# A change to a kernel

A Trainium2 kernel in raw Bass. Each change is traced through the code before it is run; then its result is given, and at the end why.

## The inputs

From the reference program:

~~~python
kernel_name = 'mk_macaron_d1_jaxref_r8_098fc4'
~~~

The reference program's inputs, by name, type and shape:

~~~text
L0_attn_x: float32 [1, 2048, 128]
L0_attn_W_qkv: float32 [384, 128]
L0_attn_b_qkv: float32 [384]
L0_ffn_group_centroids: float32 [8, 128]
L0_ffn_expert_centroids: float32 [32, 128]
L0_ffn_bias: float32 [32]
L0_ffn_wg: float32 [32, 128, 256]
L0_ffn_wu: float32 [32, 128, 256]
L0_ffn_wd: float32 [32, 256, 128]
L0_ffn_sg: float32 [128, 256]
L0_ffn_su: float32 [128, 256]
L0_ffn_sd: float32 [256, 128]
~~~

## The kernel

This version passes the check below. Parts that the changes do not touch are left out, as marked.

~~~python
from contextlib import ExitStack
import numpy as np
import concourse.bass as bass
from concourse import mybir
F32 = mybir.dt.float32
U32 = mybir.dt.uint32
ALU = mybir.AluOpType
ACT = mybir.ActivationFunctionType
AX = mybir.AxisListType
P = 128
D = 128
TOKENS = 2048
TILES = TOKENS // P
GT = 4
GROUPS = TILES // GT
GW = GT * P
E = 32
NG = 8
EPG = E // NG
K = 4
H = 256
HC = H // P
CAP = max(1, int(TOKENS / E * K * 1.25))
FULL = CAP // P
REST = CAP - FULL * P
ST = FULL + 1
SLOTS = E * CAP
FAR = 1 << 16
ROW = D + 2
HEADS = 16
DH = D // HEADS
HB = 4
ROPE_BASE = 10000.0
LN_EPS = 1e-5
SIZES = [P] * FULL + [REST]
FILLS = 8
XB = 8
WB = 4
C_IDENT, C_TRI, C_STRICT, C_ONES, C_BLOCK = (i * P for i in range(5))
C_HEAD = 5 * P
C_IOTA = C_HEAD + HB
C_COS = C_IOTA + E
C_SIN = C_COS + TILES * DH
C_ALL = C_SIN + TILES * DH
# ... lines 45 to 62 left out
def macaron(nc, x, consts, places, wqkv, bqkv, cents, ebias, ew, sgu, sd, out):
    x_t = x.rearrange("(t p) d -> p t d", p=P)
    out_t = out.rearrange("(t p) d -> p t d", p=P)
    with ExitStack() as ctx:
        def sb(name, shape, dt=F32):
            return ctx.enter_context(nc.sbuf_tensor(name, shape, dt))
        def sem(name):
            return ctx.enter_context(nc.semaphore(name))
        slots = [nc.dram_tensor(f"slots{f}", [SLOTS, ROW], F32, kind="Internal").ap() for f in range(2)]
        routed = [nc.dram_tensor(f"routed{f}", [TOKENS * K, D], F32, kind="Internal").ap() for f in range(2)]
        bank = [ctx.enter_context(nc.psum_tensor(f"bank{i}", [P, 512], F32)) for i in range(8)]
        cst = sb("cst", [P, C_ALL])
        plc = sb("plc", [P, TILES * K], U32)
        w_qkv = sb("w_qkv", [P, 3 * D])
# ... lines 77 to 82 left out
        w_sgu = sb("w_sgu", [P, 2 * H])
# ... lines 84 to 86 left out
        xres = sb("xres", [P, TILES * D])
# ... lines 88 to 92 left out
        xf = {k: sb(f"xf_{k}", [P, GT, D]) for k in "af"}
        xfT = {k: sb(f"xfT_{k}", [P, GW]) for k in "af"}
        rn0 = sb("rn0", [P, GT])
        rn = sb("rn", [P, GT])
        gs = sb("gs", [P, HC, GW])
        hs = sb("hs", [P, HC, GW])
# ... lines 99 to 141 left out
        qkT = [sb(f"qkT{b}", [P, 2 * P]) for b in range(2)]
        qx = sb("qx", [P, HB, P])
        pr = sb("pr", [P, HB, 4 * P])
        vp = [sb(f"vp{b}", [P, HEADS * (D + DH)]) for b in range(2)]
        oT = sb("oT", [P, P])
        kvm = sb("kvm", [P, D])
        state = sb("state", [P, D])
        ident = cst[:, C_IDENT:C_IDENT + P]
        tri = cst[:, C_TRI:C_TRI + P]
        strict = cst[:, C_STRICT:C_STRICT + P]
        ones = cst[:, C_ONES:C_ONES + P]
        block_mask = cst[:, C_BLOCK:C_BLOCK + P]
        head_mask = cst[:, C_HEAD:C_HEAD + HB]
# ... lines 155 to 166 left out
        S = {n: sem(n) for n in names}
        passed = {e: sem(f"passed_{e}") for e in ("dve", "pool", "sp")}
        AHEAD = 1
# ... lines 170 to 173 left out
        def bc(ap, axis, n):
            shape = list(ap.shape)
            shape.insert(axis, n)
            return ap.unsqueeze(axis).to_broadcast(shape)
        def expert(f, i, d):
            return XB * i + (E * f + d)
        def sent_count(f, i, d):
            return (i + (E // XB * f + d // XB + 1)) * (16 * ST)
        def xres_of(g):
            return xres[:, bass.ds(g * GW, GW)].rearrange("p (j d) -> p j d", j=GT)
        def ln_pass(f, g, second=True):
            return g if f == 0 else GROUPS + 2 * g + (1 if second else 0)
        @block.vector
        def _(dve):
            def norm(kind, n, g):
                xr = xres_of(g)
                for j in range(GT):
                    i = nc.vector.bn_stats(st[kind][:, j, :], xr[:, j, :])
                i.then_inc(S[f"stats_{kind}"], 1)
                dve.wait_ge(S[f"stats_{kind}"], n + 1)
                dve.sem_inc(passed["dve"], 1)
# ... lines 195 to 200 left out
                nc.vector.reciprocal(sq[kind][:, 0, :], ve[kind][:]).then_inc(S[f"var_inv_{kind}"], 1)
                dve.wait_ge(S[f"var_inv_{kind}"], n + 1)
                nc.vector.scalar_tensor_tensor(out=sq[kind][:, 1, :], in0=mv[kind][:, :, 1], scalar=float(D),
                                               in1=sq[kind][:, 0, :], op0=ALU.mult,
                                               op1=ALU.mult).then_inc(S[f"sq_ready_{kind}"], 1)
                dve.wait_ge(S[f"roots_{kind}"], n + 1)
                for j in range(GT):
                    nc.vector.tensor_scalar(xf[kind][:, j, :], xr[:, j, :], mv[kind][:, j, 0:1], rs[kind][:, 0, j:j + 1],
                                            ALU.subtract, ALU.mult).then_inc(S[f"xf_ready_{kind}"], 1)
            def norm_f(q, g):
                dve.wait_ge(S["xf_turned_f"], q + AHEAD)
                dve.wait_ge(S["rows_x"], q + AHEAD)
                dve.sem_inc(passed["dve"], 1)
                norm("f", q, g)
                nc.vector.tensor_scalar(rn0[:], rs["f"][:, 1, :], 1e-12, None, ALU.max).then_inc(S["norm_floor"], 1)
                dve.wait_ge(S["norm_floor"], q + 1)
                nc.vector.reciprocal(rn[:], rn0[:]).then_inc(S["norm_inv"], 1)
            def route_experts(q):
                dve.wait_ge(S["norm_inv"], q + 1)
                dve.wait_ge(S["router_out"], q + 1)
                nc.vector.tensor_tensor(sc[:], bank[6][:].rearrange("p (j e) -> p j e", j=GT)[:, :, 0:NG + E],
                                        bc(rn[:], 2, NG + E), ALU.mult).then_inc(S["scores_n"], 1)
                dve.wait_ge(S["scores_n"], q + 1)
                nc.vector.tensor_tensor(es[:], sc[:, :, NG:], bc(e_bias[:], 1, GT), ALU.add).then_inc(S["es_ready"], 1)
# ... lines 225 to 262 left out
            def route_counts(q):
                dve.wait_ge(S["v_idx"], q + 1)
                nc.vector.tensor_copy(eif[:], vi8[:, :, 0:K]).then_inc(S["v_idxf"], 1)
                dve.wait_ge(S["v_idxf"], q + 1)
                nc.vector.tensor_tensor(oh[:], bc(eif[:].rearrange("p j k -> p (j k)"), 2, E),
                                        bc(iota, 1, GT * K), ALU.is_equal).then_inc(S["hot"], 1)
                dve.wait_ge(S["hot"], q + 1)
                nc.vector.tensor_reduce(cnt[:], oh[:].rearrange("p (j k) e -> p j e k", k=K), AX.X,
                                        ALU.add).then_inc(S["count"], 1)
                dve.wait_ge(S["count"], q + 1)
                dve.wait_ge(S["seen_ready"], (GT + 1) * q + AHEAD)
                for j in range(GT):
                    nc.vector.tensor_tensor(seen[:, j + 1, :], seen[:, j, :], cnt[:, j, :],
                                            ALU.add).then_inc(S["seen_ready"], 1)
                    dve.wait_ge(S["seen_ready"], (GT + 1) * q + j + 1 + AHEAD)
            def shared_hidden(q, c):
                dve.wait_ge(S["gates_up"], HC * q + c + 1 + AHEAD)
                dve.wait_ge(S["shared_gate"], HC * q + c + 1)
                nc.vector.tensor_tensor(hs[:, c, :], gs[:, c, :], bank[7][:], ALU.mult).then_inc(S["shared_hidden"], 1)
            def route_slots(q, g):
                dve.wait_ge(S["tanh_ready"], q + 1)
                nc.vector.tensor_scalar(num[:], th[:], 1.0, None, ALU.add).then_inc(S["e_num"], 1)
                nc.vector.tensor_scalar(den[:], th[:], -1.0, 1.0, ALU.mult, ALU.add).then_inc(S["e_den"], 1)
                dve.wait_ge(S["e_den"], q + 1)
                nc.vector.reciprocal(rden[:], den[:]).then_inc(S["e_rden"], 1)
# ... lines 288 to 300 left out
                nc.vector.tensor_copy(seen[:, 0, :], seen[:, GT, :]).then_inc(S["seen_ready"], 1)
# ... lines 302 to 317 left out
            def shared_out(q, g):
                dve.wait_ge(S["shared_out"], q + 1)
                xr = xres_of(g)
                nc.vector.scalar_tensor_tensor(out=xr.rearrange("p j d -> p (j d)"), in0=bank[7][:], scalar=0.5,
                                               in1=xr.rearrange("p j d -> p (j d)"), op0=ALU.mult,
                                               op1=ALU.add).then_inc(S["base_ready"], 1)
            def feed_forward(q, g):
                norm_f(q, g)
                route_experts(q)
                route_counts(q)
                shared_hidden(q, 0)
                shared_hidden(q, 1)
                route_slots(q, g)
                shared_out(q, g)
            def experts(f):
                with dve.Fori(0, E // 2) as i:
                    for b in range(2):
                        e = E * f + 2 * i + b
                        dve.wait_ge(S["e_gate_act"], e + 1)
                        dve.wait_ge(S["e_up_out"], e + 1)
                        for c in range(HC):
                            m = nc.vector.tensor_tensor(eh[b][:, c, :], eg[:, c, :], bank[3 + c][:, 0:CAP], ALU.mult)
                        m.then_inc(S["e_hidden"], 1)
            def combine(f, g):
                n = GROUPS * f + g
                dve.wait_ge(S["yk_in"], 16 * (n + 1))
                y = yk[:, bass.ds(g * (GW * K), GW * K)].rearrange("p (j k) -> p j k", j=GT)
                nc.vector.tensor_tensor(y2[:], y[:, :, 0:2 * D], y[:, :, 2 * D:], ALU.add).then_inc(S["y_pairs"], 1)
                dve.wait_ge(S["y_pairs"], n + 1)
                nc.vector.tensor_tensor(y1[:], y2[:, :, 0:D], y2[:, :, D:], ALU.add).then_inc(S["y_sum"], 1)
                dve.wait_ge(S["y_sum"], n + 1)
                dve.wait_ge(S["base_ready"], GROUPS * (f + 1))
                xr = xres_of(g)
                nc.vector.tensor_tensor(xr, xr, y1[:], ALU.add).then_inc(S["x1_ready"], 1)
            def bias_rope(g, j):
                t = GT * g + j
                b = j % 2
                dve.wait_ge(S["qkv_out"], t + 1 + AHEAD)
                nc.vector.tensor_tensor(qkv[b][:], bank[1][:, 0:3 * D], b_qkv[:], ALU.add).then_inc(S["qkv_biased"], 1)
                dve.wait_ge(S["qkv_biased"], t + 1 + AHEAD)
                v = qkv[b][:, 0:2 * D].rearrange("p (h e) -> p h e", e=DH)
                cs = cst[:, bass.ds(t * DH + C_COS, DH)]
                sn = cst[:, bass.ds(t * DH + C_SIN, DH)]
                hf = DH // 2
                nc.vector.tensor_tensor(rc[:], v, bc(cs, 1, 2 * HEADS), ALU.mult)
                nc.vector.tensor_tensor(rr[:, :, 0:hf], v[:, :, hf:], bc(sn[:, 0:hf], 1, 2 * HEADS), ALU.mult)
                nc.vector.tensor_tensor(rr[:, :, hf:], v[:, :, 0:hf], bc(sn[:, hf:], 1, 2 * HEADS),
                                        ALU.mult).then_inc(S["rope_parts"], 1)
                dve.wait_ge(S["rope_parts"], t + 1)
                nc.vector.tensor_tensor(qk[b][:], rc[:].rearrange("p h e -> p (h e)"), rr[:].rearrange("p h e -> p (h e)"),
                                        ALU.add).then_inc(S["rope_ready"], 1)
            def attention(g, behind, ahead):
                q = g + (GROUPS - 1)
                for j in range(GT):
                    t = GT * g + j
                    b = j % 2
                    dve.wait_ge(S["qkT_ready"], t + 1 + AHEAD)
                    nc.vector.tensor_tensor(qx[:], bc(qkT[b][:, 0:P], 1, HB), bc(head_mask, 2, P),
                                            ALU.mult).then_inc(S["qx_ready"], 1)
                    for h in range(4):
                        dve.wait_ge(S["score_out"], 4 * t + h + 1)
                        nc.vector.tensor_tensor(pr[:, h, :].rearrange("p (h t) -> p h t", h=HB),
                                                bank[4 + h % 2][:].rearrange("p (h t) -> p h t", h=HB),
                                                bc(tri, 1, HB), ALU.mult).then_inc(S["masked"], 1)
                    if j + 1 < GT:
                        bias_rope(g, j + 1)
                    dve.wait_ge(S["kv_out"], t + 1)
                    nc.vector.tensor_tensor(kvm[:], bank[2][:, 0:D], block_mask, ALU.mult).then_inc(S["kv_masked"], 1)
                    dve.wait_ge(S["kv_masked"], t + 1 + AHEAD)
                    dve.wait_ge(S["state_read"], t + 1)
                    nc.vector.tensor_tensor(state[:], state[:], kvm[:], ALU.add).then_inc(S["state_ready"], 1)
                    if behind:
                        if j == 0:
                            norm_f(q, g - 1)
                        if j == 1:
                            route_experts(q)
                        if j == 2:
                            route_counts(q)
                            shared_hidden(q, 0)
                    if ahead:
                        if j == 2:
                            combine(0, g + 1)
                        if j == 3:
                            norm_a(g + 1)
                    dve.wait_ge(S["attn_out"], t + 1)
                    xj = xres[:, bass.ds(t * D, D)]
                    nc.vector.tensor_tensor(xj, xj, bank[3][:, 0:D], ALU.add).then_inc(S["x2_ready"], 1)
                if ahead:
                    bias_rope(g + 1, 0)
                if behind:
                    shared_hidden(q, 1)
                    route_slots(q, g - 1)
                    shared_out(q, g - 1)
            def norm_a(g):
                dve.wait_ge(S["x1_ready"], g + 1)
                dve.wait_ge(S["xf_turned_a"], g + AHEAD)
                dve.sem_inc(passed["dve"], 1)
                norm("a", g, g)
            for name in ("shared_hidden", "qkv_biased", "kv_masked", "masked", "x2_ready", "state_ready", "seen_ready"):
# ... lines 417 to 447 left out
            norm_a(0)
            bias_rope(0, 0)
            attention(0, False, True)
            with dve.Fori(1, GROUPS - 1) as g:
                attention(g, True, True)
            attention(GROUPS - 1, True, False)
            dve.wait_ge(S["x2_ready"], TILES + AHEAD)
            feed_forward(2 * GROUPS - 1, GROUPS - 1)
            experts(1)
# ... lines 457 to 459 left out
        def _(act):
            def roots(kind, n):
                act.wait_ge(S[f"sq_ready_{kind}"], n + 1)
                nc.scalar.activation(rs[kind][:], sq[kind][:], ACT.Sqrt).then_inc(S[f"roots_{kind}"], 1)
            def turn_f(q):
                act.wait_ge(S["xf_turned_f"], q + 1 + AHEAD)
                act.wait_ge(S["gates_up"], HC * q + AHEAD)
                nc.scalar.activation(xfT["f"][:], bank[0][:], ACT.Copy).then_inc(S["xfT_ready_f"], 1)
            def turn_a(g):
                act.wait_ge(S["xf_turned_a"], g + 1 + AHEAD)
                act.wait_ge(S["qkv_out"], GT * g + AHEAD)
                nc.scalar.activation(xfT["a"][:], bank[0][:], ACT.Copy).then_inc(S["xfT_ready_a"], 1)
            def shared_gate(q, c):
                act.wait_ge(S["gates_up"], HC * q + c + 1 + AHEAD)
                act.wait_ge(S["shared_hidden"], HC * q + AHEAD)
                nc.scalar.activation(gs[:, c, :], bank[6][:], ACT.Silu).then_inc(S["shared_gate"], 1)
            def fill_rows(q):
                act.wait_ge(S["delta"], q + 1)
                nc.scalar.activation(th[:], dlt[:], ACT.Tanh, scale=0.5).then_inc(S["tanh_ready"], 1)
                act.wait_ge(S["rows_free"], q + AHEAD)
                for j in range(GT):
                    i = nc.scalar.activation(rows[:, j, :, 0:D], bc(xf["f"][:, j, :], 1, K), ACT.Copy)
                i.then_inc(S["rows_x"], 1)
            def feed_forward(q):
                roots("f", q)
                turn_f(q)
                shared_gate(q, 0)
                shared_gate(q, 1)
                fill_rows(q)
            def spread_values(g, j):
                act.wait_ge(S["qkv_biased"], GT * g + j + 1 + AHEAD)
                b = j % 2
                nc.scalar.activation(vp[b][:].rearrange("p (h x) -> p h x", h=HEADS)[:, :, 0:DH],
                                     qkv[b][:, 2 * D:].rearrange("p (h e) -> p h e", h=HEADS),
                                     ACT.Copy).then_inc(S["vp_ready"], 1)
            def attention(g, behind, ahead):
                q = g + (GROUPS - 1)
                for j in range(GT):
                    t = GT * g + j
                    act.wait_ge(S["qk_turned"], t + 1)
                    nc.scalar.activation(qkT[j % 2][:], bank[2][:, 0:2 * P], ACT.Copy).then_inc(S["qkT_ready"], 1)
                    spread_values(g, j)
                    if behind:
                        if j == 0:
                            roots("f", q)
                        if j >= 2:
                            shared_gate(q, j - 2)
                    if ahead and j == 3:
                        roots("a", g + 1)
                    act.wait_ge(S["oT_out"], t + 1)
                    nc.scalar.activation(oT[:], bank[3][:, 0:P], ACT.Copy).then_inc(S["oT_ready"], 1)
                    if behind and j == 0:
                        turn_f(q)
                    if ahead and j == 3:
                        turn_a(g + 1)
                if behind:
                    fill_rows(q)
# ... lines 517 to 536 left out
            def experts(f):
                turn_x(f, 0, 0)
                turn_x(f, 0, 1)
                gate(f, 0, 0)
                def step(i, d):
                    if not (isinstance(i, int) and XB * i + d + 1 >= E):
                        turn_x(f, i, d + 1)
                    gate(f, i, d)
                    scale(f, i, d - 1)
                with act.Fori(0, E // XB - 1) as i:
                    for d in range(1, XB + 1):
                        step(i, d)
                for d in range(1, XB):
                    step(E // XB - 1, d)
                scale(f, E // XB - 1, XB - 1)
            for name in ("xfT_ready_a", "xfT_ready_f", "qkT_ready", "e_scaled", "rows_x"):
                act.sem_inc(S[name], AHEAD)
            act.wait_ge(S["cen_square"], 1)
            nc.scalar.activation(cen_n[:, 1:2], cen_n[:, 0:1], ACT.Sqrt).then_inc(S["cen_root"], 1)
            with act.Fori(0, GROUPS) as g:
# ... lines 557 to 560 left out
            attention(0, False, True)
            with act.Fori(1, GROUPS - 1) as g:
                attention(g, True, True)
            attention(GROUPS - 1, True, False)
# ... lines 565 to 567 left out
        def _(pe):
            def turn(kind, n):
                for j in range(GT):
                    pe.wait_ge(S[f"xf_ready_{kind}"], GT * n + j + 1)
                    i = nc.tensor.transpose(bank[0][:, j * P:(j + 1) * P], xf[kind][:, j, :], ident)
                i.then_inc(S[f"xf_turned_{kind}"], 1)
            def router(q):
                pe.wait_ge(S["xfT_ready_f"], q + 1 + AHEAD)
                for j in range(GT):
                    i = nc.tensor.matmul(bank[6][:, j * P:(j + 1) * P], xfT["f"][:, j * P:(j + 1) * P], cenT[:],
                                         start=True, stop=True)
                i.then_inc(S["router_out"], 1)
            def gate_up_shared(q, c):
                if c == 0:
                    pe.wait_ge(S["scores_n"], q + 1)
                else:
                    pe.wait_ge(S["shared_hidden"], HC * q + c + AHEAD)
                nc.tensor.matmul(bank[6][:], w_sgu[:, c * P:(c + 1) * P], xfT["f"][:], start=True, stop=True)
                nc.tensor.matmul(bank[7][:], w_sgu[:, H + c * P:H + (c + 1) * P], xfT["f"][:], start=True,
                                 stop=True).then_inc(S["gates_up"], 1)
            def prefix(q):
                pe.wait_ge(S["seen_ready"], (GT + 1) * q + GT + AHEAD)
                pe.wait_ge(S["shared_gate"], HC * (q + 1))
                nc.tensor.matmul(bank[6][:, 0:GT * E], strict, cnt[:].rearrange("p j e -> p (j e)"), start=True, stop=False)
                nc.tensor.matmul(bank[6][:, 0:GT * E], ones, seen[:, 0:GT, :].rearrange("p j e -> p (j e)"),
                                 start=False, stop=True).then_inc(S["prefix_out"], 1)
            def down_shared(q):
                pe.wait_ge(S["shared_hidden"], HC * (q + 1) + AHEAD)
# ... lines 596 to 600 left out
            def feed_forward(q):
                turn("f", q)
                router(q)
                gate_up_shared(q, 0)
                gate_up_shared(q, 1)
                prefix(q)
                down_shared(q)
# ... lines 608 to 637 left out
            def experts(f):
                turn_x(f, 0, 0)
                turn_x(f, 0, 1)
                gate_up(f, 0, 0)
                def step(i, d):
                    if not (isinstance(i, int) and XB * i + d + 1 >= E):
                        turn_x(f, i, d + 1)
                    gate_up(f, i, d)
                    down(f, i, d - 1)
                with pe.Fori(0, E // XB - 1) as i:
                    for d in range(1, XB + 1):
                        step(i, d)
                for d in range(1, XB):
                    step(E // XB - 1, d)
                down(f, E // XB - 1, XB - 1)
            def project(g, j):
                pe.wait_ge(S["xfT_ready_a"], g + 1 + AHEAD)
                pe.wait_ge(S["qkv_biased"], GT * g + j + AHEAD)
                nc.tensor.matmul(bank[1][:, 0:3 * D], xfT["a"][:, j * P:(j + 1) * P], w_qkv[:], start=True,
                                 stop=True).then_inc(S["qkv_out"], 1)
            def attention(g, behind, ahead):
                q = g + (GROUPS - 1)
                for j in range(GT):
                    t = GT * g + j
                    b = j % 2
                    pe.wait_ge(S["rope_ready"], t + 1)
                    pe.wait_ge(S["kv_masked"], t + AHEAD)
                    nc.tensor.transpose(bank[2][:, 0:P], qk[b][:, 0:D], ident)
                    nc.tensor.transpose(bank[2][:, P:2 * P], qk[b][:, D:], ident).then_inc(S["qk_turned"], 1)
                    if j + 1 < GT:
                        project(g, j + 1)
                    pe.wait_ge(S["qkT_ready"], t + 1 + AHEAD)
                    nc.tensor.matmul(bank[2][:, 0:D], qk[b][:, D:], qkv[b][:, 2 * D:], start=True,
                                     stop=True).then_inc(S["kv_out"], 1)
                    pe.wait_ge(S["qx_ready"], t + 1)
                    for h in range(4):
                        pe.wait_ge(S["masked"], 4 * t + max(h - 1, 0) + AHEAD)
                        nc.tensor.matmul(bank[4 + h % 2][:], qkT[b][32 * h:32 * h + 32, P:2 * P],
                                         qx[32 * h:32 * h + 32, :, :].rearrange("p h t -> p (h t)"), start=True,
                                         stop=True).then_inc(S["score_out"], 1)
                    if behind:
                        if j == 1:
                            router(q)
                        if j >= 2:
                            gate_up_shared(q, j - 2)
                    pe.wait_ge(S["x2_ready"], t + AHEAD)
                    pe.wait_ge(S["state_ready"], t + AHEAD)
                    nc.tensor.matmul(bank[3][:, 0:P], state[:], qkT[b][:, 0:P], start=True,
                                     stop=False).then_inc(S["state_read"], 1)
                    pe.wait_ge(S["vp_ready"], t + 1)
                    for h in range(HEADS):
                        if h % HB == 0:
                            pe.wait_ge(S["masked"], 4 * t + h // HB + 1 + AHEAD)
                        i = nc.tensor.matmul(bank[3][:, 0:P], vp[b][:, h * D:(h + 1) * D],
                                             pr[:, h // HB, (h % HB) * P:(h % HB + 1) * P],
                                             start=False, stop=(h == HEADS - 1))
                    i.then_inc(S["oT_out"], 1)
                    if behind and j == 0:
                        pe.wait_ge(S["xfT_ready_a"], g + 1 + AHEAD)
                        turn("f", q)
                    if ahead and j == 3:
                        if behind:
                            pe.wait_ge(S["xfT_ready_f"], q + 1 + AHEAD)
                        turn("a", g + 1)
                    pe.wait_ge(S["oT_ready"], t + 1)
                    nc.tensor.transpose(bank[3][:, 0:P], oT[:], ident).then_inc(S["attn_out"], 1)
                if ahead:
                    project(g + 1, 0)
                if behind:
                    prefix(q)
                    down_shared(q)
# ... lines 709 to 718 left out
            pe.wait_ge(S["base_ready"], GROUPS)
            experts(0)
            pe.wait_ge(S["e_scaled"], E + AHEAD)
            turn("a", 0)
            project(0, 0)
            attention(0, False, True)
            with pe.Fori(1, GROUPS - 1) as g:
                attention(g, True, True)
            attention(GROUPS - 1, True, False)
            feed_forward(2 * GROUPS - 1)
            pe.wait_ge(S["base_ready"], 2 * GROUPS)
# ... lines 730 to 845 left out
def kernel(L0_attn_x, L0_attn_W_qkv, L0_attn_b_qkv, L0_ffn_group_centroids, L0_ffn_expert_centroids, L0_ffn_bias,
# ... lines 847 to 866 left out
    args = {k: nc.dram_tensor(k, v.shape, mybir.dt.from_np(v.dtype), kind="ExternalInput").ap() for k, v in ins.items()}
    args["out"] = nc.dram_tensor("out", (TOKENS, D), F32, kind="ExternalOutput").ap()
# ... lines 869 to 872 left out
~~~

## The check

Each version is built for the chip and then run in the instruction-level simulator with its race detector on. The run must end, and the outputs must be finite and agree with the reference within bounds. A version can fail by a data race, a semaphore race, a deadlock, NaN or inf, wrong values, a read of memory that it has not written, or a refusal by the build. The simulator fills memory that was never written with NaN and refuses most reads of bytes that still belong to an earlier tile.

## Change 1, to the kernel above

~~~diff
--- before.py
+++ after.py
@@ -141,7 +141,7 @@
         qk = [sb(f"qk{b}", [P, 2 * D]) for b in range(2)]
         qkT = [sb(f"qkT{b}", [P, 2 * P]) for b in range(2)]
         qx = sb("qx", [P, HB, P])
-        pr = sb("pr", [P, HB, 4 * P])
+        pr = [sb(f"pr{b}", [P, HB, 4 * P]) for b in range(2)]
         vp = [sb(f"vp{b}", [P, HEADS * (D + DH)]) for b in range(2)]
         oT = sb("oT", [P, P])
         kvm = sb("kvm", [P, D])
@@ -183,9 +183,11 @@
             return xres[:, bass.ds(g * GW, GW)].rearrange("p (j d) -> p j d", j=GT)
         def ln_pass(f, g, second=True):
             return g if f == 0 else GROUPS + 2 * g + (1 if second else 0)
+        def is_tile(g, j):
+            return not isinstance(g, int) or 0 <= GT * g + j < TILES
         @block.vector
         def _(dve):
-            def norm(kind, n, g):
+            def norm_stats(kind, n, g):
                 xr = xres_of(g)
                 for j in range(GT):
                     i = nc.vector.bn_stats(st[kind][:, j, :], xr[:, j, :])
@@ -203,18 +205,22 @@
                 nc.vector.scalar_tensor_tensor(out=sq[kind][:, 1, :], in0=mv[kind][:, :, 1], scalar=float(D),
                                                in1=sq[kind][:, 0, :], op0=ALU.mult,
                                                op1=ALU.mult).then_inc(S[f"sq_ready_{kind}"], 1)
+            def norm_apply(kind, n, g):
+                xr = xres_of(g)
                 dve.wait_ge(S[f"roots_{kind}"], n + 1)
                 for j in range(GT):
                     nc.vector.tensor_scalar(xf[kind][:, j, :], xr[:, j, :], mv[kind][:, j, 0:1], rs[kind][:, 0, j:j + 1],
                                             ALU.subtract, ALU.mult).then_inc(S[f"xf_ready_{kind}"], 1)
-            def norm_f(q, g):
+            def apply_f(q, g):
                 dve.wait_ge(S["xf_turned_f"], q + AHEAD)
                 dve.wait_ge(S["rows_x"], q + AHEAD)
-                dve.sem_inc(passed["dve"], 1)
-                norm("f", q, g)
+                norm_apply("f", q, g)
                 nc.vector.tensor_scalar(rn0[:], rs["f"][:, 1, :], 1e-12, None, ALU.max).then_inc(S["norm_floor"], 1)
                 dve.wait_ge(S["norm_floor"], q + 1)
                 nc.vector.reciprocal(rn[:], rn0[:]).then_inc(S["norm_inv"], 1)
+            def apply_a(g):
+                dve.wait_ge(S["xf_turned_a"], g + AHEAD)
+                norm_apply("a", g, g)
             def route_experts(q):
                 dve.wait_ge(S["norm_inv"], q + 1)
                 dve.wait_ge(S["router_out"], q + 1)
@@ -278,7 +284,7 @@
             def shared_hidden(q, c):
                 dve.wait_ge(S["gates_up"], HC * q + c + 1 + AHEAD)
                 dve.wait_ge(S["shared_gate"], HC * q + c + 1)
-                nc.vector.tensor_tensor(hs[:, c, :], gs[:, c, :], bank[7][:], ALU.mult).then_inc(S["shared_hidden"], 1)
+                nc.vector.tensor_tensor(hs[:, c, :], gs[:, c, :], bank[0][:], ALU.mult).then_inc(S["shared_hidden"], 1)
             def route_slots(q, g):
                 dve.wait_ge(S["tanh_ready"], q + 1)
                 nc.vector.tensor_scalar(num[:], th[:], 1.0, None, ALU.add).then_inc(S["e_num"], 1)
@@ -322,7 +328,10 @@
                                                in1=xr.rearrange("p j d -> p (j d)"), op0=ALU.mult,
                                                op1=ALU.add).then_inc(S["base_ready"], 1)
             def feed_forward(q, g):
-                norm_f(q, g)
+                dve.wait_ge(S["base_ready"], q + AHEAD)
+                dve.sem_inc(passed["dve"], 1)
+                norm_stats("f", q, g)
+                apply_f(q, g)
                 route_experts(q)
                 route_counts(q)
                 shared_hidden(q, 0)
@@ -346,13 +355,15 @@
                 dve.wait_ge(S["y_pairs"], n + 1)
                 nc.vector.tensor_tensor(y1[:], y2[:, :, 0:D], y2[:, :, D:], ALU.add).then_inc(S["y_sum"], 1)
                 dve.wait_ge(S["y_sum"], n + 1)
-                dve.wait_ge(S["base_ready"], GROUPS * (f + 1))
+                dve.wait_ge(S["base_ready"], GROUPS * (f + 1) + AHEAD)
                 xr = xres_of(g)
                 nc.vector.tensor_tensor(xr, xr, y1[:], ALU.add).then_inc(S["x1_ready"], 1)
             def bias_rope(g, j):
                 t = GT * g + j
                 b = j % 2
                 dve.wait_ge(S["qkv_out"], t + 1 + AHEAD)
+                if is_tile(g, j - 2):
+                    dve.wait_ge(S["vp_ready"], t - 1)
                 nc.vector.tensor_tensor(qkv[b][:], bank[1][:, 0:3 * D], b_qkv[:], ALU.add).then_inc(S["qkv_biased"], 1)
                 dve.wait_ge(S["qkv_biased"], t + 1 + AHEAD)
                 v = qkv[b][:, 0:2 * D].rearrange("p (h e) -> p h e", e=DH)
@@ -366,54 +377,74 @@
                 dve.wait_ge(S["rope_parts"], t + 1)
                 nc.vector.tensor_tensor(qk[b][:], rc[:].rearrange("p h e -> p (h e)"), rr[:].rearrange("p h e -> p (h e)"),
                                         ALU.add).then_inc(S["rope_ready"], 1)
-            def attention(g, behind, ahead):
+            def queries(g, j):
+                t = GT * g + j
+                dve.wait_ge(S["qkT_ready"], t + 1 + AHEAD)
+                nc.vector.tensor_tensor(qx[:], bc(qkT[j % 2][:, 0:P], 1, HB), bc(head_mask, 2, P),
+                                        ALU.mult).then_inc(S["qx_ready"], 1)
+            def mask(g, j, h):
+                dve.wait_ge(S["score_out"], 4 * GT * g + (4 * j + h + 1))
+                nc.vector.tensor_tensor(pr[j % 2][:, h, :].rearrange("p (h t) -> p h t", h=HB),
+                                        bank[4 + h % 2][:].rearrange("p (h t) -> p h t", h=HB),
+                                        bc(tri, 1, HB), ALU.mult).then_inc(S["masked"], 1)
+            def keep_own(g, j):
+                dve.wait_ge(S["state_ready"], GT * g + j + AHEAD)
+                dve.wait_ge(S["kv_out"], GT * g + j + 1)
+                nc.vector.tensor_tensor(kvm[:], bank[2][:, 0:D], block_mask, ALU.mult).then_inc(S["kv_masked"], 1)
+            def add_state(g, j):
+                t = GT * g + j
+                dve.wait_ge(S["kv_masked"], t + 1 + AHEAD)
+                dve.wait_ge(S["state_read"], t + 1)
+                nc.vector.tensor_tensor(state[:], state[:], kvm[:], ALU.add).then_inc(S["state_ready"], 1)
+            def add_attention(g, j):
+                t = GT * g + j
+                dve.wait_ge(S["attn_out"], t + 1)
+                xj = xres[:, bass.ds(t * D, D)]
+                nc.vector.tensor_tensor(xj, xj, bank[6][:, 0:D], ALU.add).then_inc(S["x2_ready"], 1)
+            def attention(g, j, behind, ahead):
                 q = g + (GROUPS - 1)
-                for j in range(GT):
-                    t = GT * g + j
-                    b = j % 2
-                    dve.wait_ge(S["qkT_ready"], t + 1 + AHEAD)
-                    nc.vector.tensor_tensor(qx[:], bc(qkT[b][:, 0:P], 1, HB), bc(head_mask, 2, P),
-                                            ALU.mult).then_inc(S["qx_ready"], 1)
-                    for h in range(4):
-                        dve.wait_ge(S["score_out"], 4 * t + h + 1)
-                        nc.vector.tensor_tensor(pr[:, h, :].rearrange("p (h t) -> p h t", h=HB),
-                                                bank[4 + h % 2][:].rearrange("p (h t) -> p h t", h=HB),
-                                                bc(tri, 1, HB), ALU.mult).then_inc(S["masked"], 1)
-                    if j + 1 < GT:
-                        bias_rope(g, j + 1)
-                    dve.wait_ge(S["kv_out"], t + 1)
-                    nc.vector.tensor_tensor(kvm[:], bank[2][:, 0:D], block_mask, ALU.mult).then_inc(S["kv_masked"], 1)
-                    dve.wait_ge(S["kv_masked"], t + 1 + AHEAD)
-                    dve.wait_ge(S["state_read"], t + 1)
-                    nc.vector.tensor_tensor(state[:], state[:], kvm[:], ALU.add).then_inc(S["state_ready"], 1)
+                if is_tile(g, j + 1):
+                    queries(g, j + 1)
+                if is_tile(g, j + 2):
+                    bias_rope(g, j + 2)
+                if is_tile(g, j):
+                    add_state(g, j)
+                if is_tile(g, j + 1):
+                    mask(g, j + 1, 0)
+                if is_tile(g, j - 1):
+                    add_attention(g, j - 1)
+                if is_tile(g, j + 1):
+                    mask(g, j + 1, 1)
+                    keep_own(g, j + 1)
+                if j == 0:
+                    if ahead:
+                        dve.wait_ge(S["x1_ready"], g + 2)
+                        dve.sem_inc(passed["dve"], 1)
+                        norm_stats("a", g + 1, g + 1)
                     if behind:
-                        if j == 0:
-                            norm_f(q, g - 1)
-                        if j == 1:
-                            route_experts(q)
-                        if j == 2:
-                            route_counts(q)
-                            shared_hidden(q, 0)
+                        dve.wait_ge(S["x2_ready"], GT * g + AHEAD)
+                        dve.sem_inc(passed["dve"], 1)
+                        norm_stats("f", q, g - 1)
                     if ahead:
-                        if j == 2:
-                            combine(0, g + 1)
-                        if j == 3:
-                            norm_a(g + 1)
-                    dve.wait_ge(S["attn_out"], t + 1)
-                    xj = xres[:, bass.ds(t * D, D)]
-                    nc.vector.tensor_tensor(xj, xj, bank[3][:, 0:D], ALU.add).then_inc(S["x2_ready"], 1)
-                if ahead:
-                    bias_rope(g + 1, 0)
-                if behind:
+                        apply_a(g + 1)
+                    if behind:
+                        apply_f(q, g - 1)
+                if j in (1, 2) and not behind:
+                    combine(0, j + 1)
+                if j == 1 and behind:
+                    route_experts(q)
+                if j == 2 and behind:
+                    route_counts(q)
+                    shared_hidden(q, 0)
+                if j == 3 and behind:
                     shared_hidden(q, 1)
                     route_slots(q, g - 1)
+                if is_tile(g, j + 1):
+                    mask(g, j + 1, 2)
+                    mask(g, j + 1, 3)
+                if j == 3 and behind:
                     shared_out(q, g - 1)
-            def norm_a(g):
-                dve.wait_ge(S["x1_ready"], g + 1)
-                dve.wait_ge(S["xf_turned_a"], g + AHEAD)
-                dve.sem_inc(passed["dve"], 1)
-                norm("a", g, g)
-            for name in ("shared_hidden", "qkv_biased", "kv_masked", "masked", "x2_ready", "state_ready", "seen_ready"):
+            for name in ("shared_hidden", "qkv_biased", "kv_masked", "masked", "x2_ready", "state_ready", "seen_ready", "base_ready"):
                 dve.sem_inc(S[name], AHEAD)
             nc.vector.memset(empty[:], 0.0).then_inc(S["empty_set"], 1)
             nc.vector.memset(zeros[:], 0.0).then_inc(S["empty_set"], 1)
@@ -445,12 +476,20 @@
             nc.vector.memset(seen[:, 0, :], 0.0).then_inc(S["empty_set"], 1)
             dve.wait_ge(S["empty_set"], 9)
             combine(0, 0)
-            norm_a(0)
+            dve.wait_ge(S["x1_ready"], 1)
+            norm_stats("a", 0, 0)
+            apply_a(0)
+            combine(0, 1)
             bias_rope(0, 0)
-            attention(0, False, True)
+            attention(0, -1, False, False)
+            for j in range(GT):
+                attention(0, j, False, True)
             with dve.Fori(1, GROUPS - 1) as g:
-                attention(g, True, True)
-            attention(GROUPS - 1, True, False)
+                for j in range(GT):
+                    attention(g, j, True, True)
+            for j in range(GT):
+                attention(GROUPS - 1, j, True, False)
+            attention(GROUPS - 1, GT, False, False)
             dve.wait_ge(S["x2_ready"], TILES + AHEAD)
             feed_forward(2 * GROUPS - 1, GROUPS - 1)
             experts(1)
@@ -464,7 +503,7 @@
             def turn_f(q):
                 act.wait_ge(S["xf_turned_f"], q + 1 + AHEAD)
                 act.wait_ge(S["gates_up"], HC * q + AHEAD)
-                nc.scalar.activation(xfT["f"][:], bank[0][:], ACT.Copy).then_inc(S["xfT_ready_f"], 1)
+                nc.scalar.activation(xfT["f"][:], bank[7][:], ACT.Copy).then_inc(S["xfT_ready_f"], 1)
             def turn_a(g):
                 act.wait_ge(S["xf_turned_a"], g + 1 + AHEAD)
                 act.wait_ge(S["qkv_out"], GT * g + AHEAD)
@@ -472,7 +511,7 @@
             def shared_gate(q, c):
                 act.wait_ge(S["gates_up"], HC * q + c + 1 + AHEAD)
                 act.wait_ge(S["shared_hidden"], HC * q + AHEAD)
-                nc.scalar.activation(gs[:, c, :], bank[6][:], ACT.Silu).then_inc(S["shared_gate"], 1)
+                nc.scalar.activation(gs[:, c, :], bank[7][:], ACT.Silu).then_inc(S["shared_gate"], 1)
             def fill_rows(q):
                 act.wait_ge(S["delta"], q + 1)
                 nc.scalar.activation(th[:], dlt[:], ACT.Tanh, scale=0.5).then_inc(S["tanh_ready"], 1)
@@ -492,27 +531,29 @@
                 nc.scalar.activation(vp[b][:].rearrange("p (h x) -> p h x", h=HEADS)[:, :, 0:DH],
                                      qkv[b][:, 2 * D:].rearrange("p (h e) -> p h e", h=HEADS),
                                      ACT.Copy).then_inc(S["vp_ready"], 1)
-            def attention(g, behind, ahead):
+            def attention(g, j, behind, ahead):
                 q = g + (GROUPS - 1)
-                for j in range(GT):
-                    t = GT * g + j
-                    act.wait_ge(S["qk_turned"], t + 1)
-                    nc.scalar.activation(qkT[j % 2][:], bank[2][:, 0:2 * P], ACT.Copy).then_inc(S["qkT_ready"], 1)
-                    spread_values(g, j)
+                t = GT * g + j
+                if is_tile(g, j + 1):
+                    act.wait_ge(S["qk_turned"], t + 2)
+                    nc.scalar.activation(qkT[(j + 1) % 2][:], bank[2][:, 0:2 * P], ACT.Copy).then_inc(S["qkT_ready"], 1)
+                    spread_values(g, j + 1)
+                if j == 0:
+                    if ahead:
+                        roots("a", g + 1)
                     if behind:
-                        if j == 0:
-                            roots("f", q)
-                        if j >= 2:
-                            shared_gate(q, j - 2)
-                    if ahead and j == 3:
-                        roots("a", g + 1)
+                        roots("f", q)
+                if j == 1:
+                    if ahead:
+                        turn_a(g + 1)
+                    if behind:
+                        turn_f(q)
+                if is_tile(g, j):
                     act.wait_ge(S["oT_out"], t + 1)
                     nc.scalar.activation(oT[:], bank[3][:, 0:P], ACT.Copy).then_inc(S["oT_ready"], 1)
-                    if behind and j == 0:
-                        turn_f(q)
-                    if ahead and j == 3:
-                        turn_a(g + 1)
-                if behind:
+                if j in (2, 3) and behind:
+                    shared_gate(q, j - 2)
+                if j == 3 and behind:
                     fill_rows(q)
             def turn_x(f, i, d):
                 e = expert(f, i, d)
@@ -549,7 +590,7 @@
                 for d in range(1, XB):
                     step(E // XB - 1, d)
                 scale(f, E // XB - 1, XB - 1)
-            for name in ("xfT_ready_a", "xfT_ready_f", "qkT_ready", "e_scaled", "rows_x"):
+            for name in ("xfT_ready_a", "xfT_ready_f", "qkT_ready", "e_scaled", "rows_x", "oT_ready"):
                 act.sem_inc(S[name], AHEAD)
             act.wait_ge(S["cen_square"], 1)
             nc.scalar.activation(cen_n[:, 1:2], cen_n[:, 0:1], ACT.Sqrt).then_inc(S["cen_root"], 1)
@@ -558,18 +599,25 @@
             experts(0)
             roots("a", 0)
             turn_a(0)
-            attention(0, False, True)
+            attention(0, -1, False, False)
+            for j in range(GT):
+                attention(0, j, False, True)
             with act.Fori(1, GROUPS - 1) as g:
-                attention(g, True, True)
-            attention(GROUPS - 1, True, False)
+                for j in range(GT):
+                    attention(g, j, True, True)
+            for j in range(GT):
+                attention(GROUPS - 1, j, True, False)
             feed_forward(2 * GROUPS - 1)
             experts(1)
         @block.tensor
         def _(pe):
             def turn(kind, n):
+                to = bank[0 if kind == "a" else 7]
+                if kind == "f":
+                    pe.wait_ge(S["base_ready"], n + AHEAD)
                 for j in range(GT):
                     pe.wait_ge(S[f"xf_ready_{kind}"], GT * n + j + 1)
-                    i = nc.tensor.transpose(bank[0][:, j * P:(j + 1) * P], xf[kind][:, j, :], ident)
+                    i = nc.tensor.transpose(to[:, j * P:(j + 1) * P], xf[kind][:, j, :], ident)
                 i.then_inc(S[f"xf_turned_{kind}"], 1)
             def router(q):
                 pe.wait_ge(S["xfT_ready_f"], q + 1 + AHEAD)
@@ -578,16 +626,14 @@
                                          start=True, stop=True)
                 i.then_inc(S["router_out"], 1)
             def gate_up_shared(q, c):
-                if c == 0:
-                    pe.wait_ge(S["scores_n"], q + 1)
-                else:
+                if c:
+                    pe.wait_ge(S["shared_gate"], HC * q + c)
                     pe.wait_ge(S["shared_hidden"], HC * q + c + AHEAD)
-                nc.tensor.matmul(bank[6][:], w_sgu[:, c * P:(c + 1) * P], xfT["f"][:], start=True, stop=True)
-                nc.tensor.matmul(bank[7][:], w_sgu[:, H + c * P:H + (c + 1) * P], xfT["f"][:], start=True,
+                nc.tensor.matmul(bank[7][:], w_sgu[:, c * P:(c + 1) * P], xfT["f"][:], start=True, stop=True)
+                nc.tensor.matmul(bank[0][:], w_sgu[:, H + c * P:H + (c + 1) * P], xfT["f"][:], start=True,
                                  stop=True).then_inc(S["gates_up"], 1)
             def prefix(q):
                 pe.wait_ge(S["seen_ready"], (GT + 1) * q + GT + AHEAD)
-                pe.wait_ge(S["shared_gate"], HC * (q + 1))
                 nc.tensor.matmul(bank[6][:, 0:GT * E], strict, cnt[:].rearrange("p j e -> p (j e)"), start=True, stop=False)
                 nc.tensor.matmul(bank[6][:, 0:GT * E], ones, seen[:, 0:GT, :].rearrange("p j e -> p (j e)"),
                                  start=False, stop=True).then_inc(S["prefix_out"], 1)
@@ -651,60 +697,82 @@
                     step(E // XB - 1, d)
                 down(f, E // XB - 1, XB - 1)
             def project(g, j):
-                pe.wait_ge(S["xfT_ready_a"], g + 1 + AHEAD)
+                pe.wait_ge(S["xfT_ready_a"], g + (j // GT + 1 + AHEAD))
                 pe.wait_ge(S["qkv_biased"], GT * g + j + AHEAD)
-                nc.tensor.matmul(bank[1][:, 0:3 * D], xfT["a"][:, j * P:(j + 1) * P], w_qkv[:], start=True,
+                nc.tensor.matmul(bank[1][:, 0:3 * D], xfT["a"][:, j % GT * P:(j % GT + 1) * P], w_qkv[:], start=True,
                                  stop=True).then_inc(S["qkv_out"], 1)
-            def attention(g, behind, ahead):
+            def scores(g, j, h):
+                pe.wait_ge(S["qx_ready"], GT * g + j + 1)
+                pe.wait_ge(S["masked"], 4 * GT * g + (4 * j + h - 1 + AHEAD))
+                nc.tensor.matmul(bank[4 + h % 2][:], qkT[j % 2][32 * h:32 * h + 32, P:2 * P],
+                                 qx[32 * h:32 * h + 32, :, :].rearrange("p h t -> p (h t)"), start=True,
+                                 stop=True).then_inc(S["score_out"], 1)
+            def weigh_values(g, j, h):
+                pe.wait_ge(S["masked"], 4 * GT * g + (4 * j + h + 1 + AHEAD))
+                for n in range(HB * h, HB * (h + 1)):
+                    i = nc.tensor.matmul(bank[3][:, 0:P], vp[j % 2][:, n * D:(n + 1) * D],
+                                         pr[j % 2][:, h, n % HB * P:(n % HB + 1) * P],
+                                         start=False, stop=(n == HEADS - 1))
+                if h == HEADS // HB - 1:
+                    i.then_inc(S["oT_out"], 1)
+            def attention(g, j, behind, ahead):
                 q = g + (GROUPS - 1)
-                for j in range(GT):
-                    t = GT * g + j
-                    b = j % 2
-                    pe.wait_ge(S["rope_ready"], t + 1)
-                    pe.wait_ge(S["kv_masked"], t + AHEAD)
+                t = GT * g + j
+                now, after = is_tile(g, j), is_tile(g, j + 1)
+                if after:
+                    b = (j + 1) % 2
+                    pe.wait_ge(S["rope_ready"], t + 2)
+                    pe.wait_ge(S["kv_masked"], t + 1 + AHEAD)
                     nc.tensor.transpose(bank[2][:, 0:P], qk[b][:, 0:D], ident)
                     nc.tensor.transpose(bank[2][:, P:2 * P], qk[b][:, D:], ident).then_inc(S["qk_turned"], 1)
-                    if j + 1 < GT:
-                        project(g, j + 1)
-                    pe.wait_ge(S["qkT_ready"], t + 1 + AHEAD)
+                if now:
+                    pe.wait_ge(S["oT_ready"], t + AHEAD)
+                    pe.wait_ge(S["state_ready"], t + AHEAD)
+                    nc.tensor.matmul(bank[3][:, 0:P], state[:], qkT[j % 2][:, 0:P], start=True,
+                                     stop=False).then_inc(S["state_read"], 1)
+                    pe.wait_ge(S["vp_ready"], t + 1)
+                    weigh_values(g, j, 0)
+                if is_tile(g, j + 2):
+                    project(g, j + 2)
+                if after:
+                    pe.wait_ge(S["qkT_ready"], t + 2 + AHEAD)
                     nc.tensor.matmul(bank[2][:, 0:D], qk[b][:, D:], qkv[b][:, 2 * D:], start=True,
                                      stop=True).then_inc(S["kv_out"], 1)
-                    pe.wait_ge(S["qx_ready"], t + 1)
-                    for h in range(4):
-                        pe.wait_ge(S["masked"], 4 * t + max(h - 1, 0) + AHEAD)
-                        nc.tensor.matmul(bank[4 + h % 2][:], qkT[b][32 * h:32 * h + 32, P:2 * P],
-                                         qx[32 * h:32 * h + 32, :, :].rearrange("p h t -> p (h t)"), start=True,
-                                         stop=True).then_inc(S["score_out"], 1)
+                if now:
+                    weigh_values(g, j, 1)
+                if j == 1:
+                    if ahead:
+                        turn("a", g + 1)
                     if behind:
-                        if j == 1:
-                            router(q)
-                        if j >= 2:
-                            gate_up_shared(q, j - 2)
+                        turn("f", q)
+                if is_tile(g, j - 1):
+                    if j % GT == 0:
+                        pe.wait_ge(S["pos_part"], q + j // GT)
+                    if j == 2 and behind:
+                        pe.wait_ge(S["scores_n"], q + 1)
+                    pe.wait_ge(S["oT_ready"], t + AHEAD)
+                    pe.wait_ge(S["x2_ready"], t - 1 + AHEAD)
+                    nc.tensor.transpose(bank[6][:, 0:D], oT[:], ident).then_inc(S["attn_out"], 1)
+                if after:
+                    scores(g, j + 1, 0)
+                    scores(g, j + 1, 1)
+                if now:
+                    weigh_values(g, j, 2)
+                if behind and j in (1, 3):
                     pe.wait_ge(S["x2_ready"], t + AHEAD)
-                    pe.wait_ge(S["state_ready"], t + AHEAD)
-                    nc.tensor.matmul(bank[3][:, 0:P], state[:], qkT[b][:, 0:P], start=True,
-                                     stop=False).then_inc(S["state_read"], 1)
-                    pe.wait_ge(S["vp_ready"], t + 1)
-                    for h in range(HEADS):
-                        if h % HB == 0:
-                            pe.wait_ge(S["masked"], 4 * t + h // HB + 1 + AHEAD)
-                        i = nc.tensor.matmul(bank[3][:, 0:P], vp[b][:, h * D:(h + 1) * D],
-                                             pr[:, h // HB, (h % HB) * P:(h % HB + 1) * P],
-                                             start=False, stop=(h == HEADS - 1))
-                    i.then_inc(S["oT_out"], 1)
-                    if behind and j == 0:
-                        pe.wait_ge(S["xfT_ready_a"], g + 1 + AHEAD)
-                        turn("f", q)
-                    if ahead and j == 3:
-                        if behind:
-                            pe.wait_ge(S["xfT_ready_f"], q + 1 + AHEAD)
-                        turn("a", g + 1)
-                    pe.wait_ge(S["oT_ready"], t + 1)
-                    nc.tensor.transpose(bank[3][:, 0:P], oT[:], ident).then_inc(S["attn_out"], 1)
-                if ahead:
-                    project(g + 1, 0)
-                if behind:
+                if behind and j == 1:
+                    router(q)
+                if behind and j == 3:
                     prefix(q)
+                if behind and j >= 2:
+                    gate_up_shared(q, j - 2)
+                if after:
+                    scores(g, j + 1, 2)
+                if now:
+                    weigh_values(g, j, 3)
+                if after:
+                    scores(g, j + 1, 3)
+                if behind and j == 3:
                     down_shared(q)
             for name in ("xf_turned_a", "xf_turned_f", "gates_up", "qkv_out"):
                 pe.sem_inc(S[name], AHEAD)
@@ -716,17 +784,22 @@
             pe.wait_ge(S["small_in"], 16 * 5)
             with pe.Fori(0, GROUPS) as g:
                 feed_forward(g)
-            pe.wait_ge(S["base_ready"], GROUPS)
+            pe.wait_ge(S["base_ready"], GROUPS + AHEAD)
             experts(0)
             pe.wait_ge(S["e_scaled"], E + AHEAD)
             turn("a", 0)
             project(0, 0)
-            attention(0, False, True)
+            attention(0, -1, False, False)
+            for j in range(GT):
+                attention(0, j, False, True)
             with pe.Fori(1, GROUPS - 1) as g:
-                attention(g, True, True)
-            attention(GROUPS - 1, True, False)
+                for j in range(GT):
+                    attention(g, j, True, True)
+            for j in range(GT):
+                attention(GROUPS - 1, j, True, False)
+            attention(GROUPS - 1, GT, False, False)
             feed_forward(2 * GROUPS - 1)
-            pe.wait_ge(S["base_ready"], 2 * GROUPS)
+            pe.wait_ge(S["base_ready"], 2 * GROUPS + AHEAD)
             experts(1)
         @block.gpsimd
         def _(pool):
~~~

### Trace

**1. Hunks.**
- `pr` becomes two buffers of 8192 B per partition.
- `is_tile` is added; it is true for a register `g`.
- `norm` splits into `norm_stats` and `norm_apply`, with `apply_f` and `apply_a`.
- `shared_hidden` reads bank 0.
- DVE `feed_forward` and `combine` wait on `base_ready` with AHEAD.
- `bias_rope` gains a `vp_ready` wait.
- DVE `attention` becomes one step per j; `add_attention` reads bank 6; `base_ready` is pre-incremented; a new prologue follows.
- ACT `turn_f` and `shared_gate` read bank 7; ACT steps are reordered; `oT_ready` is pre-incremented.
- PE: `turn("f")` goes to bank 7, gate/up go to banks 7/0, `prefix` loses a wait, `project` wraps j, and the `oT` transpose goes to bank 6.

**2. Coverage.** GROUPS=4, TILES=16.
- Steps run at t=-1 and t=0..15, plus t=16 on DVE and PE.
- Work for tile j+1 covers 0..15. Work for j+2 covers 1..15, and tile 0 is in the prologue. Work for j-1 covers 0..15.
- `combine(0,·)` runs 0 and 1 in the prologue, then 2 and 3 at g=0, j=1,2.
- `x1_ready >= g+2` needs 2, 3, 4 at g=0, 1, 2; each count is produced earlier on DVE.
- With a register g in 1..2, the indices stay within tiles 3..13.

**3. Bank 1 and `xfT["a"]`.**
- `project(g,j+2)` waits `qkv_biased >= t+2+AHEAD`, so tile t+1 has left the bank.
- Can `turn_a(g+1)` overwrite columns that group g still needs? It waits `qkv_out >= 4(g+1)+AHEAD`, which is tile 4g+3, projected in PE step j=1 ahead of `turn("a")`.
- At j=2, `project(g,4)` waits `xfT_ready_a >= g+3`: the pre-increment plus g+2 copies. It reads columns `4%4*P`, the first tile of group g+1.

**4. Bank 2, `qk`, `qkv`, `qkT`, `vp`.**
- The transposes of tile t+1 wait `rope_ready t+2` and `kv_masked t+1+AHEAD`, that is `keep_own(t)`. At t=-1 both values are 1.
- The kv matmul waits `qkT_ready t+2+AHEAD`.
- `bias_rope(t+2)` overwrites `qkv[b]` of tile t. ACT's read is covered by `vp_ready >= t+1`. PE's kv read precedes `project(t+2)`.
- The Trainium skill, "TensorE: Matmul & The Clock Gate", states that matmuls start and end in program order, so `qkv_out` covers that read.
- ACT's writes of `qkT` and `vp` for tile t+1 follow `qk_turned t+2`, issued after every matmul of PE step t-1, the last readers of tile t-1's copies.

**5. Banks 4/5, `qx`, `pr`.**
- For tile T, `scores(h)` waits `masked >= 4T+h-1+1`, meaning 4T+h-1 masks are done.
- h=0 needs mask 2 of T-1, the last reader of bank 4. h=1 needs mask 3 of T-1 (bank 5). h=2 and h=3 need masks 0 and 1 of T.
- These waits also separate different row tiles that write one bank.
- `queries(t+1)` overwrites `qx` after DVE waited on `score_out` for mask 3 of tile t.
- `pr[(j+1)%2]` was last read by `weigh_values` of t-1, which precede the `score_out` being waited on.

**6. Bank 3, `oT`, `state`, `kvm`.**
- The `start=True` matmul waits `oT_ready >= t+1`: the pre-increment plus t copies.
- No other write to bank 3 falls inside the accumulation group.
- Can ACT overwrite `oT` before tile t-1 is transposed? The copy waits `oT_out t+1` from `weigh_values(3)`, which comes later in PE order than that transpose.
- `keep_own(t+1)` waits `state_ready t+1+AHEAD`, and `add_state(t)` waits `state_read t+1`.

**7. Bank 6, with three writers.**
- The transpose of tile t-1 waits `x2_ready t-1+AHEAD`, so tile t-2 has been read.
- `router` at j=1 and `prefix` at j=3 wait `x2_ready t+AHEAD`.
- The j=2 transpose waits `scores_n q+1`, the router's reader.
- At j%4=0 the wait on `pos_part` is 4 (g=1, q=4), 5 (g=2), 6 (g=3) and 7 (j=4). This matches one increment per `route_slots`. The increment of `pos_part` is left out.
- In `feed_forward`, `router` follows `turn("f")` with its `base_ready` wait, and `prefix` follows `seen_ready`, which DVE produces after its own `scores_n` wait.
- For q=7, DVE waits `x2_ready 17` before producing `xf_ready_f`.

**8. Banks 7 and 0.**
- `turn("f",q)` waits `base_ready q+1`, that is `shared_out(q-1)`.
- Gate c=0 lost its wait. Bank 7's reader `turn_f` is covered by `xfT_ready_f` in `router`.
- Bank 0's reader `turn_a(g+1)` is covered by `project(g,4)` earlier in step 2. At g=3 there is no such turn.
- c=1 waits `shared_gate 2q+1` and `shared_hidden 2q+2`.
- `down_shared` waits `shared_hidden 2q+3`, whose producer waited on the second Silu.
- The next `turn("a")` into bank 0 comes after that same wait.

**9. Cycles, g=1.**
- j=0: DVE needs `attn_out` (from `oT_ready` of the previous step), scores 0/1 and `kv_out`, all reachable. ACT runs `roots` a then f, in the order of DVE's stats. `xf_turned_a 3` and `rows_x 5` are already met.
- j=1: `route_experts` needs `router`, which needs `x2_ready` from earlier in the DVE step and `turn_f`, placed before ACT's `oT` wait.
- j=2: `shared_hidden(q,0)` needs Silu, which sits behind the `oT_out` wait. PE reaches `weigh_values(3)` through `scores(j+1,2)`, which needs only mask 0, already done. Masks 2 and 3 are not required.
- j=3: the same path leads to `tanh_ready`. `scores(j+1,3)` needs mask 1, then `down_shared` feeds `shared_out`.
- The printed waits form no cycle.

**10. Same-engine hazards on DVE.**
- `combine(0,3)` writes `y1`, which `combine(0,2)` read. No `x1_ready 3` wait lies between them. The Trainium skill, "VectorE: DVE Perf Modes", warns about read-after-write; this pair is write-after-read. DVE waits for the completion of later DVE instructions in between (`qkv_biased`, `rope_parts`, `y_pairs`), which is the cover here.
- From the prologue on, the `xres` reads in `norm_stats` follow `x1_ready` or `x2_ready 4g+1`.
- ACT rewrites `rs` only after the later `sq_ready`.

**11. Remaining places.**
- The printed `base_ready` waits are shifted consistently: 5 and 9 on PE, 5 and 9 in `combine`.
- `passed["dve"]` receives one increment fewer, and no printed line waits on it.
- The Pool and SP code, including the `yk_in` loads, is left out.
- The new operands are fp32 with at most one PSUM input each. SBUF grows by 8 KiB, and the total cannot be formed.

**12. Weighing.** No printed line shows an unordered access, an unreachable count or a wrong index. The riskiest new access is the `oT` transpose into the shared bank 6. It is closed by `pe.wait_ge(S["pos_part"], q + j // GT)`, the `scores_n` wait and the `x2_ready` wait. The remaining risk lies in step 10's `y1` pair and in the omitted lines. The version should pass.

Verdict before the run: it passes the check (chance of passing: 72 in 100).

### Result

The version passed the check.

## Why change 1 passed

A near version failed with a data race:

~~~text
RaceCondition: Single-core race (core 0)
WRITE(kvm) without proper synchronization with prior op READ(kvm) which is DVE instruction #387, but this WRITE is only synchronized with DVE instructions through #385.
Prior Instruction I-363 : DVE TensorTensor wait:S[state_read]>=1 out=[dt.float32@state_set:[[128, 128], [1, 128]]] in=[dt.float32@state_set:[[128, 128], [1, 128]], dt.float32@kvm_set:[[128, 128], [1, 128]]] op=AluOpType.add  update:S[state_ready]++1
[cut]
~~~

From that version to this one:

~~~diff
--- before.py
+++ after.py
@@ -389,4 +389,5 @@
                                         bc(tri, 1, HB), ALU.mult).then_inc(S["masked"], 1)
             def keep_own(g, j):
+                dve.wait_ge(S["state_ready"], GT * g + j + AHEAD)
                 dve.wait_ge(S["kv_out"], GT * g + j + 1)
                 nc.vector.tensor_tensor(kvm[:], bank[2][:, 0:D], block_mask, ALU.mult).then_inc(S["kv_masked"], 1)
~~~

The change moves the write of `kvm` for tile t+1 (`keep_own(g, j + 1)`) into the same DVE step as `add_state(g, j)`, which reads tile t's `kvm`. In the passing kernel this pair was likely ordered by a chain across engines. The `kvm` write's wait on `kv_out` t+2 followed the PE's `pe.wait_ge(S["state_ready"], t + AHEAD)` (value t+1) only in the previous tile, so the cover there came from later DVE completions: `qx_ready`, which the PE awaits before the score matmuls whose `score_out` DVE then waits for, and, where `bias_rope` lies between, `qkv_biased` and `rope_parts`.

In the new order `queries` and `bias_rope` come before `add_state`. The kv matmul of tile t+1 follows only a PE wait for `add_state(t-1)`. No wait therefore covers the read.

`dve.wait_ge(S["state_ready"], GT * g + j + AHEAD)` supplies that cover. For tile 1 the value is 2: the pre-increment plus `add_state(0)`. For tile 0 it is 1, which is already met.

Without that line, the message names the reader: I-363, the add of `state` and `kvm` that waits `state_read>=1`, which is `add_state` of tile 0. The write is synchronized only through DVE #385 and the read is #387. The writer is cut off but is likely `keep_own` of tile 1.

The deciding rule comes from the message: a same-engine write-after-read on DVE needs a wait or an explicit drain. The Trainium skill, "VectorE: DVE Perf Modes", measures only read-after-write. Whether this pair does harm on a chip is not run.

The trace in hindsight. Step 6 decided it: it quoted `keep_own(t+1)`'s wait on `state_ready t+1+AHEAD`, the line whose absence races. Step 12 nevertheless ranked bank 6 as the riskiest access, not `kvm`.

Step 11's "`passed["dve"]` receives one increment fewer" holds. The prologue's `norm_a(0)` loses one, and the other `sem_inc` lines of `norm_f` and `norm_a` move into `feed_forward` and `attention`. 

Step 7 (`pos_part` increment) and step 11 (Pool, SP, `yk_in`) rested on left-out lines. The pass settles the SBUF growth, and it settles those and the `y1` pair of step 10 for the simulator only.

To carry over. When a change reorders steps on one engine around a single-buffered tile, check that each rewrite of the tile follows a wait or an explicit drain that covers the instruction that last read it, even on the same engine. Waits that used to lie between the two may have moved.
